# A change to a kernel

A Trainium2 kernel in raw Bass. Each change is traced through the code before it is run; then its result is given, and at the end why.

## The inputs

The reference program's inputs, by name, type and shape:

~~~text
L0_attn_x: float32 [4, 1024, 256]
L0_attn_w_qkv: float32 [6144, 256]
L0_attn_w_out: float32 [256, 2048]
L0_ffn_up_kernel: float32 [256, 1024]
L0_ffn_up_bias: float32 [1024]
L0_ffn_down_kernel: float32 [1024, 256]
L0_ffn_down_bias: float32 [256]
~~~

## The kernel

This version passes the check below. Parts that the changes do not touch are left out, as marked.

~~~python
import math
from contextlib import ExitStack
import numpy as np
import concourse.bass as bass
from concourse import mybir
F32 = mybir.dt.float32
F32R = mybir.dt.float32r
U32 = mybir.dt.uint32
ACT = mybir.ActivationFunctionType
ALU = mybir.AluOpType
AXX = mybir.AxisListType.X
BATCH, SEQ, DIM = 4, 1024, 256
HEADS, HEAD = 16, 128
FF = 1024
P = 128
TOK = BATCH * SEQ
TILES = TOK // P
BT = SEQ // P
CT = DIM // P
# ... lines 20 to 23 left out
HALF = SEQ // 2
PAIRS = BATCH * HEADS // 2
PAIRS_PER_SEQ = HEADS // 2
CHUNK = 2 * P
QUARTERS = SEQ // CHUNK
SEQ_CHUNKS = HEADS * QUARTERS
PAIR_GROUPS = 12
# ... lines 31 to 34 left out
MX_COLS = 2 * DIM * FF // P
ROUNDS = PAIRS // 2
SEQ_ROUNDS = PAIRS_PER_SEQ // 2
MX_STEP = MX_COLS // ROUNDS
LN_STEP = TILES // ROUNDS
MX_HALF = MX_COLS // 2
SPLIT = 2
def layer(nc, d):
    with ExitStack() as ctx:
        def sb(name, shape, dt=F32):
            return ctx.enter_context(nc.sbuf_tensor(name, shape, dt))
        def sem(name):
            return ctx.enter_context(nc.semaphore(name))
        def pb(name, shape):
            return ctx.enter_context(nc.psum_tensor(name, shape, F32))
        w_split = nc.dram_tensor("w_qkv_parts", [PAIRS_PER_SEQ, P, 2, CT, WCOLS], F32, kind="Internal").ap()
        wo_split = nc.dram_tensor("w_out_parts", [PAIRS_PER_SEQ, P, 2, 2, DIM], F32, kind="Internal").ap()
        ident = sb("ident", [P, P])
        cos = sb("cos", [P, SEQ])
        sin = sb("sin", [P, SEQ])
        seq_parts = sb("seq_parts", [P, BATCH, 2, CT, SEQ], F32R)
        x_hi, x_lo = seq_parts[:, 0, 0], seq_parts[:, 0, 1]
# ... lines 57 to 62 left out
        qk_hi, qk_lo = seq_parts[:, 1], seq_parts[:, 2]
        v_rows = sb("v_rows", [P, 2, BT - SPLIT, 2 * HEAD])
        v_hi = sb("v_hi", [P, 2, SPLIT, 2 * HEAD], F32R)
        p_hi = seq_parts[:, 3, 0].rearrange("p c s -> p (c s)")[:, 0:2 * SPLIT * CHUNK].rearrange(
            "p (s a j q) -> p s a j q", s=2, a=2 * QUADS, j=SPLIT)
        v_lo = seq_parts[:, 3, 1].rearrange("p c s -> p (c s)")[:, 0:4 * SPLIT * HEAD].rearrange(
            "p (b j d) -> p b j d", b=2, j=SPLIT)
        rope_a = sb("rope_a", [P, 2, HALF])
        rope_b = sb("rope_b", [P, 2, HALF])
        probs = sb("probs", [P, 4, SEQ])
# ... lines 73 to 79 left out
        inv_sum = sb("inv_sum", [P, 16])
        ln_x = sb("ln_x", [P, LN_STEP, DIM])
        ln_xn = sb("ln_xn", [P, LN_STEP, DIM])
        ln_hi = sb("ln_hi", [P, CT, LN_STEP * P], F32R)
        ln_lo = sb("ln_lo", [P, CT, LN_STEP * P], F32R)
        ln_mean = sb("ln_mean", [P, BT])
        ln_sq = sb("ln_sq", [P, BT])
        ln_var = sb("ln_var", [P, BT])
        ln_guess = sb("ln_guess", [P, BT])
        ln_step = sb("ln_step", [P, BT])
        ln_rstd = sb("ln_rstd", [P, BT])
        minus_half = sb("minus_half", [P, BT])
        mx_raw = sb("mx_raw", [P, MX_STEP])
        mx_abs = sb("mx_abs", [P, MX_STEP])
        mx_q = sb("mx_q", [P, MX_STEP])
        mx_amax = sb("mx_amax", [P, MX_STEP // BLOCK])
        mx_half = sb("mx_half", [P, MX_STEP // BLOCK])
        mx_inv = sb("mx_inv", [P, MX_STEP // BLOCK])
        mx_turned = sb("mx_turned", [P, MX_STEP])
        up_w = sb("up_w", [P, MX_COLS // 2], F32R)
        down_w = w_parts[:, :, :, :].rearrange("p a b c -> p (a b c)")[:, 0:MX_COLS // 2]
        g_full = probs[:, 0, :].rearrange("p (a b) -> p a b", a=2)
        g_hi, g_lo = (seq_parts[:, 3, part].rearrange("p c (a s) -> p (c a) s", a=2) for part in range(2))
        y_in = probs[:, 1:3, :].rearrange("p s (t c) -> p s t c", c=DIM)
        y_out = y[:, :, :].rearrange("p (s t) c -> p s t c", s=2)
        up_bias = sb("up_bias", [P, FT])
        down_bias = sb("down_bias", [P, DIM])
        s_ps = [pb(f"s_ps{i}", [P, SEQ]) for i in range(2)]
        slot_ps = pb("slot_ps", [P, 2, 512])
        up_ps = [s_ps[0][:, 0:HALF], s_ps[0][:, HALF:SEQ]]
        y_ps = [s_ps[1][:, :].rearrange("p (t c) -> p t c", c=DIM),
                slot_ps[:, :, :].rearrange("p a b -> p (a b)").rearrange("p (t c) -> p t c", c=DIM)]
        o_ps = pb("o_ps", [P, 512])
        w_ps = pb("w_ps", [P, 512])
        FIRST_BANKS = [s_ps[1][:, 0:512], s_ps[1][:, 512:1024], w_ps[:, :], o_ps[:, :], slot_ps[:, 0], slot_ps[:, 1],
# ... lines 115 to 121 stand in the diff
        w_ready = {k: sem(f"w_ready_{k}") for k in PARTS}
        w_stored = {k: sem(f"w_stored_{k}") for k in PARTS}
        wo_loaded = [sem(f"wo_loaded{i}") for i in range(2)]
        wo_hi_ready = [sem(f"wo_hi{i}") for i in range(2)]
        wo_ready = [sem(f"wo_ready{i}") for i in range(2)]
        wo_stored = [sem(f"wo_stored{i}") for i in range(2)]
        proj_ready = sem("proj_ready")
        rope_in = sem("rope_in")
        rope_step = {"pool": sem("rope_step"), "dve": sem("rope_step_dve")}
        rope_mult = sem("rope_mult")
        rope_sum = sem("rope_sum")
        rope_hi = sem("rope_hi")
        first_keys_pool = sem("first_keys_pool")
        first_qk_dve = sem("first_qk_dve")
        qk_ready = sem("qk_ready")
        v_ready = sem("v_ready")
        v_lo_ready = sem("v_lo_ready")
        p_hi_ready = sem("p_hi_ready")
        p_lo_ready = sem("p_lo_ready")
        scores_ready = sem("scores_ready")
        max_ready = sem("max_ready")
        probs_ready = sem("probs_ready")
        blocks_turned = sem("blocks_turned")
        keys_moved = [sem(f"keys_moved{n}") for n in range(4)]
        o_ready = sem("o_ready")
        o_hi_ready = sem("o_hi_ready")
        o_lo_ready = sem("o_lo_ready")
        inv_ready = sem("inv_ready")
        out_ready = sem("out_ready")
        y_added = sem("y_added")
        y_loaded = [sem(f"y_loaded{c}") for c in range(QUARTERS)]
        y_stored = sem("y_stored")
        ln_loaded = sem("ln_loaded")
        ln_sum_ready = sem("ln_sum_ready")
        ln_centred = sem("ln_centred")
# ... lines 157 to 174 left out
        mx_stored = sem("mx_stored")
        mx_w_loaded = [sem("up_w_loaded"), sem("down_w_loaded")]
        bias_loaded = sem("bias_loaded")
        seq_loaded = [None] + [sem(f"seq_loaded{b}") for b in range(1, BATCH)]
# ... lines 179 to 198 left out
        def group_at(k, slot, last):
# ... lines 200 to 202 left out
            ahead = k // 8 + (1 if k % 8 >= 2 else 0)
            if last and ahead > 1:
                return None
            return (*g, ahead)
# ... lines 207 to 213 left out
        def steps(eng, step):
            for k in range(PEELED):
                step(0, k, True, False)
            with eng.Fori(0, ROUNDS - 1) as i:
# ... lines 218 to 222 left out
            for k in range(PEELED, 18):
                step(ROUNDS - 1, k, False, True)
        def steps_splitting(eng, step):
# ... lines 226 to 237 left out
            for k in range(PEELED):
                step(SEQ_ROUNDS, k, False, False, False)
            with eng.Fori(SEQ_ROUNDS, ROUNDS - 1) as i:
                rounds(i, False)
            for k in range(PEELED, 18):
                step(ROUNDS - 1, k, False, True, False)
        GROUPS_FF = TOK // HALF
        GT = HALF // P
        FIRST_HALVES = (slice(0, BT // 2), slice(BT // 2, BT))
        LN_COLS = slice(0, LN_STEP)
        def ln_tile(i):
            return (i * LN_STEP + BT) % TILES
        @block.sync
        def _(sp):
            def load_part(p, pw, part, first=False):
                if not first:
                    sp.wait_ge(w_ready[part], p * 16)
                sp.dma_start(w_raw[:, :, PARTS[part]], d["w_qkv"][pw][:, :, PARTS[part]]).then_inc(w_loaded[part], 16)
            def load_wo(p, pw, h, first=False):
                if not first:
                    sp.wait_ge(wo_ready[h], p * 16)
                sp.dma_start(wo_raw[:, h, :], d["w_out"][pw][:, h, :]).then_inc(wo_loaded[h], 16)
            def store_part(p, part):
                sp.wait_ge(w_ready[part], (p + 1) * 16)
                sp.dma_start(w_split[p][:, :, :, PARTS[part]],
                             w_parts[:, :, :, PARTS[part]].bitcast(F32)).then_inc(w_stored[part], 16)
            def store_wo(p, h):
                sp.wait_ge(wo_ready[h], (p + 1) * 16)
                sp.dma_start(wo_split[p][:, h], wo_parts[:, h].bitcast(F32)).then_inc(wo_stored[h], 16)
            def reload_part(p, part):
                sp.wait_ge(w_stored[part], PAIRS_PER_SEQ * 16)
                sp.wait_ge(proj_ready, (p - 1) * PAIR_GROUPS + USED[part])
                sp.dma_start(w_parts[:, :, :, PARTS[part]].bitcast(F32),
                             w_split[p % PAIRS_PER_SEQ][:, :, :, PARTS[part]]).then_inc(w_ready[part], 16)
            def reload_wo(p, h):
# ... lines 273 to 282 stand in the diff
                sp.wait_ge(y_added, b * SEQ_CHUNKS + (SEQ_CHUNKS - QUARTERS + 1 + c))
                sp.dma_start(d["y"][:, bass.ds(b * BT + 2 * c, 2), :], y[:, 2 * c:2 * c + 2, :]).then_inc(y_stored, 16)
            def load_ln(i):
                sp.dma_start(ln_x[:, :, :], d["x"][:, bass.ds(ln_tile(i), LN_STEP), :]).then_inc(ln_loaded, 16)
            def load_mx(i):
                sp.dma_start(mx_raw[:, :], d["mx_rows"][:, bass.ds(i * MX_STEP, MX_STEP)]).then_inc(mx_loaded, 16)
            def store_ln(i):
                sp.wait_ge(ln_lo_ready, i + 1)
                tok = bass.ds(ln_tile(i) * P, LN_STEP * P)
                sp.dma_start(d["xnt"][0][:, :, tok], ln_hi[:, :, :].bitcast(F32)).then_inc(ln_stored, 16)
                sp.dma_start(d["xnt"][1][:, :, tok], ln_lo[:, :, :].bitcast(F32)).then_inc(ln_stored, 16)
            def store_mx(i):
                sp.wait_ge(mx_copied, i + 1)
                sp.dma_start(d["mx"][:, bass.ds(i * MX_STEP, MX_STEP)], mx_turned[:, :]).then_inc(mx_stored, 16)
            for c in range(QUARTERS):
                load_y(0, c)
            load_part(0, 0, "qk0", True)
            sp.dma_start(ident[:, :], d["ident"]).then_inc(ident_loaded, 16)
            load_part(0, 0, "v", True)
            for name, dst in (("cos", cos), ("sin", sin)):
                sp.dma_start(dst[:, :], d[name]).then_inc(const_loaded, 16)
            load_part(0, 0, "qk1", True)
            load_wo(0, 0, 0, True)
            load_wo(0, 0, 1, True)
            load_ln(0)
            load_mx(0)
            for part in ("qk0", "v", "qk1"):
                store_part(0, part)
                load_part(1, 1, part)
            store_wo(0, 0)
            load_wo(1, 1, 0)
            def move_tile(c, k, t):
                slot = k % 2
                sp.wait_ge(blocks_turned, c * 2 + t + 1)
                if t == 0 and c >= 2:
                    sp.wait_ge(o_ready, c - 1)
                for a in range(QUADS):
                    sp.dma_start(keys_first[:, slot, t * QUADS + a].rearrange("p j q -> p (j q)").bitcast(F32),
                                 turned_blocks[a * QUAD:(a + 1) * QUAD, slot, t].rearrange("p b j q -> p b (j q)")
                                 ).then_inc(keys_moved[k % 4], 16)
            def batch(b, first, last):
                for n in range(SEQ_CHUNKS):
                    p, j, k8 = b * PAIRS_PER_SEQ + n // 8, n // 8, n % 8
                    r, k = b * SEQ_ROUNDS + n // 16, n % 16
                    move_tile(b * SEQ_CHUNKS + n, n, 1)
                    if not first:
                        if 1 <= n <= QUARTERS:
                            sp.wait_ge(y_stored, (b - 1) * (QUARTERS * 16) + 16 * n)
# ... lines 331 to 341 stand in the diff
                        if k8 == at + 2 and p + 1 < PAIRS_PER_SEQ:
                            store_part(p + 1, part)
                            if p + 2 < PAIRS_PER_SEQ:
                                load_part(p + 2, p + 2, part)
                    if k8 == 3 and p >= PAIRS_PER_SEQ:
                        reload_wo(p, 1)
                    if k8 == 6 and PAIRS_PER_SEQ <= p + 1 < PAIRS:
                        reload_wo(p + 1, 0)
                    if k8 == 5 and p < PAIRS_PER_SEQ:
                        store_wo(p, 1)
                        if p + 1 < PAIRS_PER_SEQ:
                            load_wo(p + 1, p + 1, 1)
                    if k8 == 0 and 0 < p < PAIRS_PER_SEQ:
                        store_wo(p, 0)
                        if p + 1 < PAIRS_PER_SEQ:
                            load_wo(p + 1, p + 1, 0)
                    last_round = last and n // 16 == SEQ_ROUNDS - 1
                    if k == 7:
                        store_ln(r)
                        if not last_round:
                            load_ln(r + 1)
                    if k == 14:
                        store_mx(r)
                        if not last_round:
                            load_mx(r + 1)
# ... lines 367 to 381 stand in the diff
                                     d["mx"][:, MX_COLS - MX_STEP:]).then_inc(mx_w_loaded[1], 16)
                    if not (last and n == SEQ_CHUNKS - 1):
                        move_tile(b * SEQ_CHUNKS + n + 1, n + 1, 0)
            move_tile(0, 0, 0)
            batch(0, True, False)
            for b in range(1, BATCH - 1):
                batch(b, False, False)
            batch(BATCH - 1, False, True)
            def load_seq(b):
                for part in range(2):
                    sp.dma_start(seq_parts[:, b % 3, part].bitcast(F32),
                                 d["xnt"][part][:, :, b * SEQ:(b + 1) * SEQ]).then_inc(seq_loaded[b], 16)
            def load_rows(g, n):
                sp.dma_start(y_in[:, n], d["y"][:, bass.ds(g * GT, GT), :]).then_inc(y_in_loaded[n], 16)
            def store_rows(g, n):
                sp.wait_ge(rows_ready, (g + 1) * 2)
                sp.dma_start(d["out"][:, bass.ds(g * GT, GT), :], y_out[:, n]).then_inc(out_stored[n], 16)
            sp.wait_ge(scores_ready, TOK * HEADS // P)
            load_seq(1)
            load_seq(2)
            for c in range(QUARTERS):
                store_y(BATCH - 1, c)
            sp.wait_ge(blocks_turned, TOK * HEADS // P)
            for n in range(2):
                load_rows(n, n)
            sp.wait_ge(y_stored, BATCH * QUARTERS * 16)
            for g in range(GROUPS_FF):
                store_rows(g, g % 2)
                if g + 2 < GROUPS_FF:
                    load_rows(g + 2, g % 2)
                if g == 1:
                    sp.wait_ge(up_ready, 2 * FT)
                    load_seq(3)
            for n in range(2):
                sp.wait_ge(out_stored[n], 16 * (GROUPS_FF // 2))
        def rope_slot(p, m):
            if isinstance(p, int) and p == 0 and m in (2, 3):
                first_rows = turned_blocks[:, 1].rearrange("p t b j q -> p (t b j q)")[:, (m - 2) * SEQ:(m - 1) * SEQ]
                return first_rows[:, 0:HALF], first_rows[:, HALF:SEQ]
# ... lines 421 to 425 left out
        def rotate(eng, engine, p, part, n, name, before):
            m = qk_number(part, n)
            head, kind, half = qk_slot(part, n)
            cols = slice(half * HALF, (half + 1) * HALF)
            a, b = rope_slot(p, m)
            hi, lo = qk_hi[:, head, kind, cols], qk_lo[:, head, kind, cols]
# ... lines 432 to 437 left out
            engine.tensor_tensor(a, a, cos[:, cols], ALU.mult).then_inc(own, 1)
            engine.tensor_tensor(b, b, sin[:, cols], ALU.mult).then_inc(own, 1)
# ... lines 440 to 444 left out
            return engine.tensor_tensor(lo, total, hi.bitcast(F32), ALU.subtract)
# ... lines 446 to 448 left out
        def _(pool):
            def rotated_sum(p, part, n):
                m = qk_number(part, n)
                half = qk_slot(part, n)[2]
                cols = slice(half * HALF, (half + 1) * HALF)
                a, b = rope_a[:, m % 2, :], rope_b[:, m % 2, :]
                pool.wait_ge(rope_in, p * 8 + m + 1)
                nc.gpsimd.tensor_tensor(a, a, cos[:, cols], ALU.mult).then_inc(rope_mult, 1)
                nc.gpsimd.tensor_tensor(b, b, sin[:, cols], ALU.mult).then_inc(rope_mult, 1)
                pool.wait_ge(rope_mult, (p * 8 + m - FIRST_ROTATED) * 2 + 2)
                nc.gpsimd.tensor_tensor(a, a, b, ALU.add).then_inc(rope_sum, 1)
            def rotated_low(p, part, n):
                m = qk_number(part, n)
                head, kind, half = qk_slot(part, n)
                cols = slice(half * HALF, (half + 1) * HALF)
                pool.wait_ge(rope_hi, p * 8 + m - FIRST_ROTATED + 1)
                total, hi, lo = rope_a[:, m % 2, :], qk_hi[:, head, kind, cols], qk_lo[:, head, kind, cols]
                if kind == 1:
                    total, hi, lo = by_remainder(total), as_remainders(hi), as_remainders(lo)
                nc.gpsimd.tensor_tensor(lo, total, hi.bitcast(F32), ALU.subtract).then_inc(qk_ready, 1)
            def probs_low(c, k):
# ... lines 470 to 472 left out
                nc.gpsimd.tensor_tensor(low, low.bitcast(F32), p_hi[:, slot, :, :, :].bitcast(F32),
                                        ALU.subtract).then_inc(p_lo_ready, 1)
            def w_low(p, part):
                cols = PARTS[part]
                pool.wait_ge(w_hi_ready[part], p + 1)
                nc.gpsimd.tensor_tensor(w_lo[:, :, cols], w_raw[:, :, cols], w_hi[:, :, cols].bitcast(F32),
                                        ALU.subtract).then_inc(w_ready[part], 16)
            def wo_low(p, h):
                pool.wait_ge(wo_hi_ready[h], p + 1)
                nc.gpsimd.tensor_tensor(wo_lo[:, h, :], wo_raw[:, h, :], wo_hi[:, h, :].bitcast(F32),
                                        ALU.subtract).then_inc(wo_ready[h], 16)
# ... lines 484 to 499 left out
            def step(i, k, first, last, splitting):
# ... lines 501 to 505 left out
                k8 = k % 8
                p = i * 2 + k // 8
                more_pairs = not (last and k >= 8)
                more = splitting and not (isinstance(p, int) and p + 1 >= PAIRS_PER_SEQ)
                if not (first and k == 0):
                    probs_low(c - 1, k - 1)
                if k8 == 0:
# ... lines 513 to 516 left out
                if k8 == 1:
# ... lines 518 to 521 left out
                if k8 == 2:
                    rotated_low(p, "qk1", 3)
                if k8 == 3 and more_pairs:
                    rotated_sum(p + 1, "qk0", 0)
                if k8 == 4 and more_pairs:
                    rotated_low(p + 1, "qk0", 0)
                    rotated_sum(p + 1, "qk0", 1)
                if k8 == 5 and more_pairs:
                    rotated_low(p + 1, "qk0", 1)
                    rotated_sum(p + 1, "qk0", 2)
                if k8 == 6 and more_pairs:
# ... lines 533 to 535 left out
                if k8 == 7 and more_pairs:
# ... lines 537 to 539 left out
                if k8 == 0 and more:
                    w_low(p + 1, "qk0")
                if k8 == 2 and more:
                    w_low(p + 1, "v")
                if k8 == 3 and splitting:
                    wo_low(p, 1)
                if k8 == 4 and more:
                    w_low(p + 1, "qk1")
                if k8 == 6 and more:
# ... lines 549 to 558 left out
        def _(act):
            def w_high(p, part, first=False):
                cols = PARTS[part]
                act.wait_ge(w_loaded[part], (p + 1) * 16)
                if not first:
                    act.wait_ge(proj_ready, (p - 1) * 12 + USED[part])
                    act.wait_ge(w_stored[part], p * 16)
                nc.scalar.activation(w_hi[:, :, cols], w_raw[:, :, cols], ACT.Copy).then_inc(w_hi_ready[part], 1)
# ... lines 567 to 572 left out
            def take_group(p, place, part, n, parity, bank, first=False):
                act.wait_ge(proj_ready, p * 12 + place + 1)
# ... lines 575 to 592 left out
            def rotated_high(p, part, n):
                m = qk_number(part, n)
                head, kind, half = qk_slot(part, n)
                act.wait_ge(rope_sum, p * 8 + m - FIRST_ROTATED + 1)
                total, hi = rope_a[:, m % 2, :], qk_hi[:, head, kind, half * HALF:(half + 1) * HALF]
# ... lines 598 to 640 left out
            for n in range(4):
                act.wait_ge(first_turned, n + 1)
                c, cols = n % 2, slice((n // 2) * HALF, (n // 2 + 1) * HALF)
                nc.scalar.activation(x_hi[:, c, cols], s_ps[c][:, cols], ACT.Copy).then_inc(first_hi, 1)
            w_high(0, "qk1", True)
            wo_high(0, 0, True)
            for (place, part, n), bank in zip(FIRST_GROUPS, FIRST_BANKS):
                take_group(0, place, part, n, 0, bank, True)
            exponentials(0, 0, True)
            exponentials(1, 1, True)
            def step(i, k, first, last, splitting):
# ... lines 652 to 654 left out
                more = splitting and not (isinstance(p, int) and p + 1 >= PAIRS_PER_SEQ)
                more_pairs = not (last and k >= 8)
                tail = last and k >= 16
# ... lines 658 to 669 left out
                if k == 3 and not first:
                    act.wait_ge(ln_stored, i * 32)
                    act.wait_ge(mx_stored, i * 16)
                def take(slot, g):
                    take_group(i * 2 + g[3], *g[:3], g[3] % 2, slot_ps[:, slot])
                g_before = None if tail or (first and k == 0) else group_at(k - 1, 1, last)
# ... lines 676 to 681 left out
                if (k - 1, 1) == MX_SLOT:
                    act.wait_ge(mx_turned_ready, i + 1)
                    nc.scalar.activation(mx_turned[:, :], slot_ps[:, 1, 0:MX_STEP], ACT.Copy).then_inc(mx_copied, 1)
                if not tail:
# ... lines 686 to 691 left out
                    if not (last and k == 15):
# ... lines 693 to 695 left out
                    g = group_at(k, 0, last)
# ... lines 697 to 704 left out
                    if not (last and k == 15):
# ... lines 706 to 732 left out
        def _(dve):
# ... lines 734 to 746 left out
            def invert(c, k2):
                dve.wait_ge(probs_ready, c * 2 + 2)
                at = slice(k2 % 16, k2 % 16 + 2)
                nc.vector.reciprocal(inv_sum[:, at], row_sum[:, at]).then_inc(inv_ready, 1)
            def v_low(p, parity, n, bank):
                at = 2 * V_TILES[n]
                dve.wait_ge(v_ready, p * 4 + n + 1)
                nc.vector.tensor_tensor(v_lo[:, parity, at:at + 2, :], bank.rearrange("p (a b) -> p a b", a=2),
                                        v_hi[:, parity, at:at + 2, :].bitcast(F32), ALU.subtract).then_inc(v_lo_ready, 1)
            def low_out(c, slot):
                dve.wait_ge(o_hi_ready, c + 1)
                nc.vector.tensor_tensor(o_lo[:, slot, :], o_ps[:, 0:CHUNK], o_hi[:, slot, :].bitcast(F32),
                                        ALU.subtract).then_inc(o_lo_ready, 1)
            def add_out(c, k, b):
# ... lines 761 to 763 left out
                for n in range(2):
                    col = (2 * k + n) % 16
                    rows = y[:, 2 * (k % 4) + n, :]
                    last = nc.vector.scalar_tensor_tensor(rows, w_ps[:, n * DIM:(n + 1) * DIM], inv_sum[:, col:col + 1],
                                                          rows, ALU.mult, ALU.add)
                last.then_inc(y_added, 1)
# ... lines 770 to 786 left out
            def normalise(n, x, out, at):
                dve.wait_ge(ln_link, n * LN_OWN + 4)
                for t in range(at.start, at.stop):
                    last = nc.vector.tensor_scalar(out[:, t, :], x[:, t, :], ln_mean[:, t:t + 1], ln_rstd[:, t:t + 1],
                                                   ALU.add, ALU.mult)
                last.then_inc(ln_xn_ready, 1)
            blocks = lambda a: a[:, :].rearrange("p (a b) -> p a b", b=BLOCK)
            wide = lambda a: a[:, :].rearrange("p (a o) -> p a o", o=1).to_broadcast([P, MX_STEP // BLOCK, BLOCK])
# ... lines 795 to 815 left out
                    link(8, nc.vector.tensor_tensor(blocks(mx_abs), blocks(mx_abs), wide(mx_inv), ALU.mult))
                    link(9, nc.vector.tensor_scalar(mx_q[:, :], mx_abs[:, :], 5.0, 2.0, ALU.is_ge, ALU.mult))
                if part == 4:
                    link(10, at_least(3.5))
                if part == 5:
                    link(11, at_least(2.5))
                if part == 6:
                    link(12, nc.vector.tensor_scalar(mx_q[:, :], mx_q[:, :], 2.0, None, ALU.mult))
                if part == 7:
                    link(13, at_least(1.75))
                if part == 8:
                    link(14, at_least(1.25))
                if part == 9:
                    link(15, at_least(0.75))
                if part == 10:
                    nc.vector.tensor_scalar(mx_raw[:, :].bitcast(U32), mx_raw[:, :].bitcast(U32), 0x80000000, None,
                                            ALU.bitwise_and)
                if part == 11:
                    link(16, at_least(0.25))
                if part == 12:
                    link(17, nc.vector.tensor_tensor(blocks(mx_q), blocks(mx_q), wide(mx_half), ALU.mult))
                    nc.vector.tensor_tensor(mx_q[:, :].bitcast(U32), mx_raw[:, :].bitcast(U32), mx_q[:, :].bitcast(U32),
                                            ALU.bitwise_or).then_inc(mx_ready, 1)
            xn_first = probs[:, 0:2, :].rearrange("p a (b c) -> p (a b) c", c=DIM)
            for h, at in enumerate(FIRST_HALVES):
                dve.wait_ge(y_loaded[2 * h], 16)
                dve.wait_ge(y_loaded[2 * h + 1], 16)
                mean(h, y, at)
            variance(FIRST_HALVES[0], 0)
            newton(0, FIRST_HALVES[0])
            variance(FIRST_HALVES[1], BT // 2)
            normalise(0, y, xn_first, FIRST_HALVES[0])
            newton(1, FIRST_HALVES[1])
            normalise(1, y, xn_first, FIRST_HALVES[1])
            for n in range(4):
# ... lines 851 to 857 stand in the diff
            row_max(0, 0)
            row_max(1, 1)
            for (place, part, n), bank in zip(FIRST_GROUPS, FIRST_BANKS):
                if part == "v" and n in V_SPLIT:
                    v_low(0, 0, n, bank)
            turn(0, 0, 0, True)
            def step(i, k, first, last):
                c = i * 16 + k
                t = c * 2
                tail = last and k >= 16
                has_out = not (first and k < 2)
                if not tail:
                    turn(i, k, 1, first)
                if has_out:
                    low_out(c - 2, k % 2)
                g = None if tail or (first and k == 0) else group_at(k - 1, 1, last)
                if g and g[1] == "v" and g[2] in V_SPLIT:
                    v_low(i * 2 + g[3], g[3] % 2, g[2], slot_ps[:, 1])
                if (k - 1, 1) == LN_SLOT:
                    dve.wait_ge(ln_hi_ready, i + 1)
                    nc.vector.tensor_tensor(ln_lo[:, :, :], slot_ps[:, 1].rearrange("p (a b) -> p a b", a=CT),
                                            ln_hi[:, :, :].bitcast(F32), ALU.subtract).then_inc(ln_lo_ready, 1)
                if not tail and not (last and k == 15):
                    row_max(t + 2, 2 * k + 2)
                if k == 2:
                    variance(LN_COLS, i * LN_STEP + BT)
                if not tail and not (last and k == 15):
                    row_max(t + 3, 2 * k + 3)
                g = None if tail else group_at(k, 0, last)
                if g and g[1] == "v" and g[2] in V_SPLIT:
                    v_low(i * 2 + g[3], g[3] % 2, g[2], slot_ps[:, 0])
                if has_out:
                    invert(c - 2, 2 * k - 4)
                    add_out(c - 2, (k - 2) % 16, (i // 4) if k >= 2 else ((i - 1) // 4))
                if not tail and not (last and k == 15):
# ... lines 893 to 898 left out
                for part in MX_PARTS.get(k, ()):
                    if k < 15:
                        quantise(i, part)
                    elif not last:
                        quantise(i + 1, part)
            steps(dve, step)
            def split_gelu(g, f, first):
# ... lines 906 to 910 left out
                nc.vector.tensor_tensor(g_lo[:, f % 4, :], g_full[:, f % 2, :], g_hi[:, f % 4, :].bitcast(F32),
                                        ALU.subtract).then_inc(g_lo_ready, 1)
            def sum_rows(g, n, h, rounds):
                if h == 0:
                    dve.wait_ge(y_stored, BATCH * QUARTERS * 16)
# ... lines 916 to 919 left out
                rows = slice(2 * h, 2 * h + 2)
# ... lines 921 to 930 left out
            with dve.Fori(2, BATCH) as b:
                group(b, 0)
                group(b, 1)
            for h in range(2):
                sum_rows(GROUPS_FF - 1, 1, h, BATCH - 1)
        @block.tensor
        def _(pe):
# ... lines 938 to 942 left out
            def project(part, n, bank):
                if part == "v":
                    cols = PARTS["v"]
                    for t in range(2):
                        tile = 2 * V_TILES[n] + t
                        tok = slice(tile * P, (tile + 1) * P)
                        chain(bank[:, t * 256:(t + 1) * 256],
                              [term for c in range(CT) for term in
                               ((x_hi[:, c, tok], w_hi[:, c, cols]), (x_hi[:, c, tok], w_lo[:, c, cols]),
                                (x_lo[:, c, tok], w_hi[:, c, cols]))],
                              proj_ready if t == 1 else None)
                    return
                _, kind, half = qk_slot(part, n)
                col = PARTS[part].start + kind * HEAD
                cols, tok = slice(col, col + HEAD), slice(half * HALF, (half + 1) * HALF)
                chain(bank, [term for c in range(CT) for term in
                             ((w_hi[:, c, cols], x_hi[:, c, tok]), (w_hi[:, c, cols], x_lo[:, c, tok]),
                              (w_lo[:, c, cols], x_hi[:, c, tok]))], proj_ready)
            def bank_free(i, k, slot, first, last):
                for kk in (k - 1, k - 2, k - 3):
# ... lines 963 to 970 left out
                    g = group_at(kk % 16, slot, last and kk >= 0)
# ... lines 972 to 980 left out
            def scores(k2, p, tile_ready):
# ... lines 982 to 986 left out
                for h in range(2):
                    keys = slice(h * HALF, (h + 1) * HALF)
# ... lines 989 to 991 left out
            def values(i, k, first):
# ... lines 993 to 997 left out
                    pe.wait_ge(v_ready, p * 4 + 3)
                    pe.wait_ge(v_lo_ready, (p + 1) * len(V_SPLIT))
                parity, head, slot = (k // 8) % 2, (k // 4) % 2, k % 2
                cols = slice(head * HEAD, (head + 1) * HEAD)
                out = o_ps[:, 0:CHUNK]
                pe.wait_ge(p_hi_ready, c + 1)
                for kt in range(SPLIT):
                    nc.tensor.matmul(out, v_hi[:, parity, kt, cols], p_hi[:, slot, :, kt, :], start=(kt == 0), stop=False)
                    nc.tensor.matmul(out, v_lo[:, parity, kt, cols], p_hi[:, slot, :, kt, :], start=False, stop=False)
                pe.wait_ge(p_lo_ready, c + 1)
                for kt in range(SPLIT):
                    nc.tensor.matmul(out, v_hi[:, parity, kt, cols], keys_first[:, slot, :, kt, :], start=False, stop=False)
                if k % 8 == 0:
                    pe.wait_ge(v_ready, p * 4 + 4)
                for kt in range(SPLIT, BT):
                    last = nc.tensor.matmul(out, v_rows[:, parity, kt - SPLIT, cols], keys_first[:, slot, :, kt, :].bitcast(F32),
                                            start=False, stop=(kt == BT - 1))
                last.then_inc(o_ready, 1)
            def output(c, k, p, first):
                head, slot = (k // 4) % 2, k % 2
                pe.wait_ge(o_lo_ready, c + 1)
                if not first:
                    pe.wait_ge(y_added, c)
                else:
                    pe.wait_ge(v_lo_ready, len(V_SPLIT))
                if k % 4 == 0:
                    pe.wait_ge(wo_ready[head], (p + 1) * 16)
                for n in range(2):
                    rows = slice(n * P, (n + 1) * P)
                    chain(w_ps[:, n * DIM:(n + 1) * DIM],
                          ((o_hi[:, slot, rows], wo_hi[:, head, :]), (o_hi[:, slot, rows], wo_lo[:, head, :]),
                           (o_lo[:, slot, rows], wo_hi[:, head, :])), out_ready if n == 1 else None)
            down_blocks = down_w.rearrange("p (m f n) -> p m f n", m=CT, f=FT)
            seq_cols = seq_parts[:, :, :, :, :].rearrange("p b h c s -> p (b h c s)")
            def up(b, n, f):
# ... lines 1033 to 1040 stand in the diff
                    c, part = m // 2, m % 2
                    block_at = (2 * f + c) * P
                    at = (b % 3) * (2 * CT * SEQ) + ((part * CT + c) * SEQ + n * HALF)
                    ins = nc.tensor.matmul(up_ps[f % 2], up_w[:, block_at:block_at + P], seq_cols[:, at:at + HALF],
                                           start=(m == 0), stop=(m == 2 * CT - 1))
                ins.then_inc(up_ready, 1)
            def down(b, n, f):
                pe.wait_ge(g_lo_ready, (b * 2 + n) * FT + f + 1)
                if f == 0 and b > 0:
                    pe.wait_ge(rows_ready, (b * 2 + n - 1) * 2)
                for t in range(GT):
                    for m, part in enumerate((g_hi, g_lo)):
                        ins = nc.tensor.matmul(y_ps[n][:, t, :], part[:, f % 4, t * P:(t + 1) * P], down_blocks[:, :, f, :],
                                               start=(f == 0 and m == 0 and t % 2 == 0),
                                               stop=(f == FT - 1 and m == 1 and t % 2 == 1))
                ins.then_inc(down_ready, 1)
            pe.wait_ge(ident_loaded, 16)
            xn_first = probs[:, 0:2, :].rearrange("p a (b c) -> p (a b) c", c=DIM)
            for h in range(2):
                pe.wait_ge(ln_xn_ready, h + 1)
                for c in range(CT):
                    for j in range(4):
                        at = h * HALF + j * P
                        ins = nc.tensor.transpose(s_ps[c][:, at:at + P], xn_first[:, h * 4 + j, c * P:(c + 1) * P], ident[:, :])
                    ins.then_inc(first_turned, 1)
# ... lines 1066 to 1072 stand in the diff
                    pe.wait_ge(v_ready, 2)
                project(part, n, bank)
            pe.wait_ge(first_qk_dve, 2)
            pe.wait_ge(first_keys_pool, 1)
            scores(0, 0, False)
            scores(1, 0, False)
            def step(i, k, first, last):
                c = i * 16 + k
                t = c * 2
                tail = last and k >= 16
                def next_scores(n):
                    if last and k == 15:
                        return
                    k2 = 2 * k + 2 + n
                    pe.wait_ge(probs_ready, t + n + 1)
                    scores(k2, i * 2 + k2 // 16, k2 % 8 == 0 or (first and k2 == 4))
                def slot(n):
                    bank = slot_ps[:, n]
                    if (k, n) == LN_SLOT:
                        bank_free(i, k, n, first, last)
                        pe.wait_ge(ln_xn_ready, i + 3)
                        for m in range(CT * LN_STEP):
                            ins = nc.tensor.transpose(bank[:, m * P:(m + 1) * P],
                                                      ln_xn[:, m % LN_STEP, (m // LN_STEP) * P:(m // LN_STEP + 1) * P], ident[:, :])
                        ins.then_inc(ln_turned, 1)
                        return
                    if (k, n) == MX_SLOT:
                        bank_free(i, k, n, first, last)
                        pe.wait_ge(mx_ready, i + 1)
                        for m in range(MX_STEP // P):
                            ins = nc.tensor.transpose(bank[:, m * P:(m + 1) * P], mx_q[:, m * P:(m + 1) * P], ident[:, :])
                        ins.then_inc(mx_turned_ready, 1)
                        return
                    g = group_at(k, n, last)
                    if not g:
                        return
                    place, part, num, ahead = g
                    if first and k == 0:
                        if n == 0:
                            pe.wait_ge(v_ready, 1)
                        else:
                            pe.wait_ge(rope_in, 6)
                    else:
# ... lines 1116 to 1123 stand in the diff
                else:
                    next_scores(0)
                    slot(0)
                    next_scores(1)
                if not (first and k < 2):
                    output(c - 2, (k - 2) % 16, i * 2 + (k - 2) // 8, first and k == 2)
                if not tail:
                    slot(1)
                if not (first and k == 0) and not (last and k == 17):
                    values(i, k - 1, first)
            steps(pe, step)
            def group(b, n, final):
                for f in range(FT):
                    if f < FT - 2:
                        up(b, n, f + 2)
                    elif n == 0:
                        up(b, 1, f + 2 - FT)
# ... lines 1141 to 1147 stand in the diff
            pe.wait_ge(mx_copied, ROUNDS)
            for b in range(BATCH):
                group(b, 0, False)
                if b < BATCH - 1:
                    pe.wait_ge(seq_loaded[b + 1], 32)
                group(b, 1, b == BATCH - 1)
def _rope_tables():
    inv = (np.float32(1.0) / np.power(np.float32(10000.0), np.arange(0, HEAD, 2, dtype=np.float32) / np.float32(HEAD))).astype(np.float32)
    angle = (np.arange(SEQ, dtype=np.float32)[None, :] * inv[:, None]).astype(np.float32)
    cos, sin = np.cos(angle.astype(np.float64)), np.sin(angle.astype(np.float64))
    return np.concatenate([cos, cos]).astype(np.float32), np.concatenate([-sin, sin]).astype(np.float32)
def build(nc, ins, outs):
    d = dict(ins)
    d["xnt"] = nc.dram_tensor("xnt_parts", [2, P, CT, TOK], F32, kind="Internal").ap()
    d["mx"] = nc.dram_tensor("mx_blocks", [P, MX_COLS], F32, kind="Internal").ap()
    d["y"] = nc.dram_tensor("x_plus_attention", [P, TILES, DIM], F32, kind="Internal").ap()
    d["out"] = outs["out"].rearrange("(t p) c -> p t c", p=P)
    d["x"] = ins["x"].rearrange("(t p) c -> p t c", p=P)
    layer(nc, d)
def kernel(L0_attn_x, L0_attn_w_qkv, L0_attn_w_out, L0_ffn_up_kernel, L0_ffn_up_bias, L0_ffn_down_kernel, L0_ffn_down_bias):
    import concourse.bacc as bacc
    from concourse.bass_utils import run_bass_kernel_spmd
    A = np.ascontiguousarray
    cos, sin = _rope_tables()
    w = np.asarray(L0_attn_w_qkv).reshape(3, HEADS // 2, 2, HEAD, CT, P)
    cols = [w[0, :, 0], w[1, :, 0], w[0, :, 1], w[1, :, 1], w[2, :, 0], w[2, :, 1]]
    w_qkv = np.concatenate(cols, axis=1).transpose(0, 3, 2, 1)
    w_out = np.asarray(L0_attn_w_out).reshape(DIM, HEADS // 2, 2, HEAD).transpose(1, 3, 2, 0)
    arrays = {
        "x": A(np.asarray(L0_attn_x).reshape(TOK, DIM)),
        "w_qkv": A(w_qkv),
        "w_out": A(w_out),
        "mx_rows": A(np.concatenate([
            np.asarray(L0_ffn_up_kernel).T.reshape(FT, P, DIM).transpose(1, 0, 2).reshape(P, FT * DIM),
            np.asarray(L0_ffn_down_kernel).T.reshape(CT, P, FF).transpose(1, 0, 2).reshape(P, CT * FF)], axis=1)),
# ... lines 1183 to 1191 left out
    return r.results[0]["out_dram"].reshape(BATCH, SEQ, DIM)
~~~

## The check

Each version is built for the chip and then run in the instruction-level simulator with its race detector on. The run must end, and the outputs must be finite and agree with the reference within bounds. A version can fail by a data race, a semaphore race, a deadlock, NaN or inf, wrong values, a read of memory that it has not written, or a refusal by the build. The simulator fills memory that was never written with NaN and refuses most reads of bytes that still belong to an earlier tile. The race detector takes semaphore waits and drains, with what follows from them, as order. Queue order serves between TensorE's matmuls and transposes, except in the row-tile case below; on another engine it does not order a compute instruction's write after an earlier compute instruction's read, whatever the distance. It also counts as data races, when nothing orders them, two engines on one PSUM bank and 32-partition quadrant, reads included; two matmuls from different row tiles of one tiling mode into one bank and quadrant; and two Pool instructions in which different Q7 cores both read or both write the same 16 partitions, the cores being counted from each operand's start partition. A wait on an engine's compute instruction covers its earlier compute instructions. Most reads of SBUF or PSUM bytes last written under another tensor's name are refused, padding included.

## Change 1, to the kernel above

~~~diff
--- before.py
+++ after.py
@@ -115,7 +115,7 @@
                        w_ps[:, :], o_ps[:, :], slot_ps[:, 1]]
         const_loaded = sem("const_loaded")
         ident_loaded = sem("ident_loaded")
-        x_ready = sem("x_ready")
+        x_ready = [sem(f"x_ready{h}") for h in range(2)]
         PARTS = {"qk0": slice(0, 256), "qk1": slice(256, 512), "v": slice(512, 768)}
         w_loaded = {k: sem(f"w_loaded_{k}") for k in PARTS}
         w_hi_ready = {k: sem(f"w_hi_{k}") for k in PARTS}
@@ -273,10 +273,9 @@
                 sp.wait_ge(wo_stored[h], PAIRS_PER_SEQ * 16)
                 sp.wait_ge(out_ready, p * 8 - (4 if h == 0 else 0))
                 sp.dma_start(wo_parts[:, h].bitcast(F32), wo_split[p % PAIRS_PER_SEQ][:, h]).then_inc(wo_ready[h], 16)
-            def load_x(b):
-                cols = bass.ds(b * SEQ, SEQ)
-                sp.dma_start(x_hi[:, :, :].bitcast(F32), d["xnt"][0][:, :, cols]).then_inc(x_ready, 16)
-                sp.dma_start(x_lo[:, :, :].bitcast(F32), d["xnt"][1][:, :, cols]).then_inc(x_ready, 16)
+            def load_x(b, half, part):
+                cols, from_cols = slice(half * HALF, (half + 1) * HALF), bass.ds(b * SEQ + half * HALF, HALF)
+                sp.dma_start(seq_parts[:, 0, part, :, cols].bitcast(F32), d["xnt"][part][:, :, from_cols]).then_inc(x_ready[half], 16)
             def load_y(b, c):
                 sp.dma_start(y[:, 2 * c:2 * c + 2, :], d["x"][:, bass.ds(b * BT + 2 * c, 2), :]).then_inc(y_loaded[c], 16)
             def store_y(b, c):
@@ -331,11 +330,17 @@
                             load_y(b, n - 1)
                         if n < QUARTERS:
                             store_y(b - 1, n)
-                    if k8 == 1:
-                        if j == PAIRS_PER_SEQ - 1 and not last:
+                    if j == PAIRS_PER_SEQ - 1 and not last:
+                        if k8 == 0:
                             sp.wait_ge(ln_stored, (b + 1) * (SEQ_ROUNDS * 32))
+                            sp.wait_ge(proj_ready, (b + 1) * (PAIRS_PER_SEQ * PAIR_GROUPS) - 2)
+                            load_x(b + 1, 0, 0)
+                        if k8 == 1:
+                            load_x(b + 1, 0, 1)
                             sp.wait_ge(proj_ready, (b + 1) * (PAIRS_PER_SEQ * PAIR_GROUPS))
-                            load_x(b + 1)
+                            load_x(b + 1, 1, 0)
+                        if k8 == 2:
+                            load_x(b + 1, 1, 1)
                     for at, part in ((0, "qk0"), (2, "v"), (4, "qk1")):
                         if k8 == at and PAIRS_PER_SEQ <= p + 1 < PAIRS:
                             reload_part(p + 1, part)
@@ -367,15 +372,21 @@
                     if last_round and k == 10:
                         sp.dma_start(up_bias[:, :], d["up_bias"]).then_inc(bias_loaded, 16)
                         sp.dma_start(down_bias[:, :], d["down_bias"].to_broadcast([P, DIM])).then_inc(bias_loaded, 16)
-                    if last_round and k == 11:
+                    if last_round and k in (6, 8):
+                        h = (k - 6) // 2
+                        if h == 0:
+                            sp.wait_ge(mx_stored, (ROUNDS - 1) * 16)
+                        sp.dma_start(up_w[:, h * (MX_HALF // 2):(h + 1) * (MX_HALF // 2)].bitcast(F32),
+                                     d["mx"][:, h * (MX_HALF // 2):(h + 1) * (MX_HALF // 2)]).then_inc(mx_w_loaded[0], 16)
+                    if last_round and k == 10:
                         sp.wait_ge(proj_ready, PAIRS * PAIR_GROUPS)
                         sp.wait_ge(ln_stored, ROUNDS * 32)
-                        load_x(0)
-                    if last_round and k == 12:
-                        sp.wait_ge(mx_stored, (ROUNDS - 1) * 16)
-                        sp.dma_start(up_w[:, :].bitcast(F32), d["mx"][:, 0:MX_HALF]).then_inc(mx_w_loaded[0], 16)
-                        sp.dma_start(down_w[:, 0:MX_HALF - MX_STEP].bitcast(F32),
-                                     d["mx"][:, MX_HALF:MX_COLS - MX_STEP]).then_inc(mx_w_loaded[1], 16)
+                    if last_round and 10 <= k < 14:
+                        load_x(0, (k - 10) // 2, k % 2)
+                    if last_round and k in (13, 14):
+                        cols = slice(0, MX_HALF // 2) if k == 13 else slice(MX_HALF // 2, MX_HALF - MX_STEP)
+                        sp.dma_start(down_w[:, cols].bitcast(F32),
+                                     d["mx"][:, MX_HALF + cols.start:MX_HALF + cols.stop]).then_inc(mx_w_loaded[1], 16)
                     if last_round and k == 15:
                         sp.wait_ge(mx_stored, ROUNDS * 16)
                         sp.dma_start(down_w[:, MX_HALF - MX_STEP:].bitcast(F32),
@@ -851,7 +862,7 @@
                 dve.wait_ge(first_hi, n + 1)
                 c, cols = n % 2, slice((n // 2) * HALF, (n // 2 + 1) * HALF)
                 nc.vector.tensor_tensor(x_lo[:, c, cols], s_ps[c][:, cols], x_hi[:, c, cols].bitcast(F32),
-                                        ALU.subtract).then_inc(x_ready, 8)
+                                        ALU.subtract).then_inc(x_ready[n // 2], 16)
             dve.wait_ge(const_loaded, 32)
             rotate(dve, nc.vector, 0, "qk0", 0, "dve", 0).then_inc(first_qk_dve, 1)
             rotate(dve, nc.vector, 0, "qk0", 2, "dve", 1).then_inc(first_qk_dve, 1)
@@ -1033,8 +1044,9 @@
                 if b == 0 and n == 0 and f < 2:
                     if f == 0:
                         pe.wait_ge(probs_ready, TOK * HEADS // P - 1)
-                        pe.wait_ge(mx_w_loaded[0], 16)
-                        pe.wait_ge(x_ready, (BATCH + 1) * 32)
+                        pe.wait_ge(mx_w_loaded[0], 32)
+                        pe.wait_ge(x_ready[0], (BATCH + 1) * 32)
+                        pe.wait_ge(x_ready[1], (BATCH + 1) * 32)
                 else:
                     pe.wait_ge(gelu_ready, b * 2 * FT + n * FT + f - 1)
                 for m in range(2 * CT):
@@ -1066,7 +1078,7 @@
             for m, ((place, part, n), bank) in enumerate(zip(FIRST_GROUPS, FIRST_BANKS)):
                 pe.wait_ge(w_ready[part], 16)
                 if m < 2:
-                    pe.wait_ge(x_ready, 16 * (m + 1))
+                    pe.wait_ge(x_ready[m], 32)
                 if m in (6, 7):
                     pe.wait_ge(rope_in, m - 3)
                 if m == 8:
@@ -1116,8 +1128,8 @@
                         bank_free(i, k, n, first, last)
                     if num == 0:
                         pe.wait_ge(w_ready[part], (i * 2 + ahead + 1) * 16)
-                    if place == 0 and ahead == 2:
-                        pe.wait_ge(x_ready, ((i + 1) // 4 + 1) * 32)
+                    if place < 2 and ahead == 2:
+                        pe.wait_ge(x_ready[place], ((i + 1) // 4 + 1) * 32)
                     project(part, num, bank)
                 if tail:
                     up(0, 0, k - 16)
@@ -1141,7 +1153,7 @@
                     elif not final:
                         up(b + 1, 0, f + 2 - FT)
                     down(b, n, f)
-            pe.wait_ge(mx_w_loaded[1], 32)
+            pe.wait_ge(mx_w_loaded[1], 48)
             pe.wait_ge(probs_ready, TOK * HEADS // P)
             pe.wait_ge(rope_in, PAIRS * 8)
             pe.wait_ge(v_ready, PAIRS * 4)
~~~

### Trace

1. The hunks, in order.
 - `x_ready` becomes a list of two semaphores.
 - `load_x(b)` becomes `load_x(b, half, part)`, one DMA over `seq_parts[:, 0, part, :, cols]`.
 - Batch loads spread over `k8` 0, 1, 2 of the last pair, with a first wait at the pair end minus 2.
 - Tail: two `up_w` loads at k 6 and 8, four `load_x(0, ..)` at k 10 to 13, `down_w` at k 13 and 14.
 - DVE: `x_lo` increments `x_ready[n // 2]` by 16.
 - PE: waits in `up`, in the first groups, in `slot` and before `group` are retuned.

2. Constants: PAIRS = 32, ROUNDS = 16, SEQ_ROUNDS = 4, SEQ_CHUNKS = 64, PAIR_GROUPS = 12, MX_COLS = 4096, MX_STEP = 256, MX_HALF = 2048, LN_STEP = 2, HALF = 512.

3. Start. DVE n = 0, 1 have cols 0:512 for c = 0, 1 and raise `x_ready[0]` to 32; n = 2, 3 raise `x_ready[1]` to 32. PE m = 0 waits `x_ready[0]` at 32, m = 1 waits `x_ready[1]` at 32. The old waits of 16 and 32 with increments of 8 marked the same two points. Bank check: m = 0 writes `s_ps[1][:, 0:512]`, last read by DVE n = 1; m = 1 writes `s_ps[1][:, 512:1024]`, last read by n = 3. Both are covered. The ACT write of `x_hi` is covered through `first_hi`, which DVE waits on.

4. Semaphore totals. Each half gets 32 from DVE, then 32 for each of batches 1, 2, 3, then 32 for the reload of batch 0: 160. `up` waits (BATCH + 1) * 32 = 160 on both. `slot` at i = 0 waits (1 // 4 + 1) * 32 = 32; at i = 3, 64; at i = 7, 96; at i = 11, 128. They match. Two DMAs share one semaphore; the Trainium skill's DMA page warns that a partial count does not say which bytes landed. Each wait asks for the sum of both DMAs, so no other DMA can supply it early: the next batch's loads follow a `proj_ready` count reached only after the groups that waited.

5. Does place 0 read only half 0? The `qk_slot` definition is left out. The first score needs keys in both halves and one query half: DVE rotates `qk0` 0 and 2, Pool one, under `first_keys_pool`. That fits n = 0, 1 as key halves 0 and 1. The old first wait at m = 0 admitted only half 0, in agreement if that first group is `qk0` 0. Place 1 runs after both waits, and all later places follow it on PE, so only place 0 depends on this. The printed lines favour half 0.

6. The early overwrite. At n = 56 SP waits `proj_ready` at (b + 1) * 96 - 2, then `load_x(b + 1, 0, 0)` writes half 0. Do the last two groups of the pair read only half 1? The place table is left out, but the first groups can be partly rebuilt. m = 6 and 7 reuse banks of m = 2 and 3 after `rope_in` 3 and 4, so m = 0 to 3 are rotated groups. m = 8 waits `v_ready` 2 for the bank of m = 5, so m = 4 and 5 are v. Slot 1 at step 0 waits `rope_in` 6, so two more rotated groups are among m = 6 to 8, the third being v.

7. In pair 0 this leaves three groups for k = 0 and 1: `qk1` 2, `qk1` 3 and v 3. `rotated_low(p, "qk1", 3)` stands at `k8 == 2`, and `values` asks for the fourth v only late (`v_ready, p * 4 + 4`). That suggests `qk1` 2 comes first of the three, leaving `qk1` 3 (half 1) and v 3. Whether v 3 is in half 1 depends on `V_TILES[3]`, which is left out. `output` for the first chunk waits on `v_lo_ready` before it writes `w_ps`, so the split v group is probably m = 6, the third v. So `V_TILES[2]` is 0, and v 3 is one of tiles pairs 1, 2, 3; only 1 would overlap half 0. No printed line shows a conflict. This stays the open risk.

8. Half 1 is written after the full count, `proj_ready` at (b + 1) * 96, at n = 57; part 1 at n = 58 follows on the same SP program. `proj_ready` rises on the last matmul of a group, and a wait on it covers earlier PE reads. The source rows: `ln_stored` at (b + 1) * 128 counts four rounds of 32. The fourth `store_ln` is issued at k = 7, n = 55, before n = 56. Both stores of each round are in the count.

9. Can SP block itself? At n = 56 it has issued `move_tile(56, 1)`, with `move_tile(57, 0)` still behind the wait. Groups with `k % 8` of 0 or 1 belong to the current pair, so all are done by PE step 57, slot 1. Step 57 needs tiles moved for chunk 56 only, in `values(56)` after its slots. Thus both `proj_ready` waits can be met, the second before `move_tile(58, 0)`, which is needed by `values(58)` at step 59.

10. PE step 58, slot 1 may wait `x_ready[1]`, whose last load comes at SP n = 58 after `move_tile(58, 1)`. That waits for `turn(58, 1)`, first in DVE step 58. Its scores were issued in PE step 57, and its softmax work needs nothing of PE step 58. `move_tile(58, 0)` needs `o_ready` 57, the end of PE step 57. No cycle. `reload_part(p + 1, "qk0")` and `store_wo(7, 0)` come later at n = 56, yet neither is needed before step 58.

11. The tail, `up_w`. At k = 6 SP waits `mx_stored` at 15 * 16 = 240; fifteen stores were issued by k = 14 of the previous round. Chunks 0:1024 and 1024:2048 lie in rounds 0 to 7. `up_w` is a buffer of its own. Two increments make 32, the wait in `up`.

12. `load_x(0, ..)`: k 10, 11, 12, 13 give (0,0), (0,1), (1,0), (1,1). Before them SP waits `proj_ready` 384 and `ln_stored` 512. The last projections end by step 57, and the last `store_ln` was issued at k = 7, so both are reachable at n = 58. Wrapped tiles 0 to 7 are stored in rounds 12 to 15.

13. `down_w` shares `w_parts`. Chunks 0:1024 and 1024:1792 at k = 13, 14 follow the wait for 384 at k = 10, after every projection read. Source columns 2048:3840 lie in rounds 8 to 14, covered by 240. The last 256 columns keep their own wait at k = 15, after `store_mx` at k = 14. Three DMAs give 48, as PE waits. The removed k = 12 wait on `mx_stored` reappears at k = 6.

14. Operands: each side of the new load is [128, CT, 512], with a contiguous last dim, partitions in dim 0, viewed as F32 on both sides. Legal. No SBUF is added, only one semaphore.

15. Weighing. Counts, order and progress close. The riskiest access is the half-0 load behind `(b + 1) * (PAIRS_PER_SEQ * PAIR_GROUPS) - 2`: it is closed only if the last two places are half-1 groups, which the rotation order supports, and otherwise it would be a data race. The forecast is a pass.

Verdict before the run: it passes the check (chance of passing: 77 in 100).

### Result

The version passed the check. It also gave the right result on a Trainium2 chip.

## Why change 1 passed

A near version failed with a semaphore race:

~~~text
SemaphoreRace: PE (I-8946) waits for semaphore $102 x_ready >= 96, which can be met by SP (I-881) (incremented it to 96) and also by SP (I-883) (incremented it to 112): on hardware the wait may pass after either.
~~~

From that version to this one:

~~~diff
--- before.py
+++ after.py
@@ -116,5 +116,5 @@
         const_loaded = sem("const_loaded")
         ident_loaded = sem("ident_loaded")
-        x_ready = sem("x_ready")
+        x_ready = [sem(f"x_ready{h}") for h in range(2)]
         PARTS = {"qk0": slice(0, 256), "qk1": slice(256, 512), "v": slice(512, 768)}
         w_loaded = {k: sem(f"w_loaded_{k}") for k in PARTS}
@@ -276,5 +276,5 @@
             def load_x(b, half, part):
                 cols, from_cols = slice(half * HALF, (half + 1) * HALF), bass.ds(b * SEQ + half * HALF, HALF)
-                sp.dma_start(seq_parts[:, 0, part, :, cols].bitcast(F32), d["xnt"][part][:, :, from_cols]).then_inc(x_ready, 16)
+                sp.dma_start(seq_parts[:, 0, part, :, cols].bitcast(F32), d["xnt"][part][:, :, from_cols]).then_inc(x_ready[half], 16)
             def load_y(b, c):
                 sp.dma_start(y[:, 2 * c:2 * c + 2, :], d["x"][:, bass.ds(b * BT + 2 * c, 2), :]).then_inc(y_loaded[c], 16)
@@ -863,5 +863,5 @@
                 c, cols = n % 2, slice((n // 2) * HALF, (n // 2 + 1) * HALF)
                 nc.vector.tensor_tensor(x_lo[:, c, cols], s_ps[c][:, cols], x_hi[:, c, cols].bitcast(F32),
-                                        ALU.subtract).then_inc(x_ready, 16)
+                                        ALU.subtract).then_inc(x_ready[n // 2], 16)
             dve.wait_ge(const_loaded, 32)
             rotate(dve, nc.vector, 0, "qk0", 0, "dve", 0).then_inc(first_qk_dve, 1)
@@ -1046,5 +1046,6 @@
                         pe.wait_ge(probs_ready, TOK * HEADS // P - 1)
                         pe.wait_ge(mx_w_loaded[0], 32)
-                        pe.wait_ge(x_ready, (BATCH + 1) * 64)
+                        pe.wait_ge(x_ready[0], (BATCH + 1) * 32)
+                        pe.wait_ge(x_ready[1], (BATCH + 1) * 32)
                 else:
                     pe.wait_ge(gelu_ready, b * 2 * FT + n * FT + f - 1)
@@ -1078,5 +1079,5 @@
                 pe.wait_ge(w_ready[part], 16)
                 if m < 2:
-                    pe.wait_ge(x_ready, 32 * (m + 1))
+                    pe.wait_ge(x_ready[m], 32)
                 if m in (6, 7):
                     pe.wait_ge(rope_in, m - 3)
@@ -1129,5 +1130,5 @@
                         pe.wait_ge(w_ready[part], (i * 2 + ahead + 1) * 16)
                     if place < 2 and ahead == 2:
-                        pe.wait_ge(x_ready, ((i + 1) // 4) * 64 + 32 * (place + 1))
+                        pe.wait_ge(x_ready[place], ((i + 1) // 4 + 1) * 32)
                     project(part, num, bank)
                 if tail:
~~~

The riskiest point is the wait before place 0 of the next sequence. At `k8 == 1` SP issues `load_x(b + 1, 0, 1)`, waits only on `proj_ready`, and issues `load_x(b + 1, 1, 0)`, so DMAs of both halves can be in flight together.

In the near version all shared one `x_ready`. DVE left it at 4 × 16 = 64, and the first three loads take it to 80, 96 and 112. PE waited for `((i + 1) // 4) * 64 + 32 * (place + 1)`, which is 96 at i = 3, place 0. The message names SP I-881 (to 96) and SP I-883 (to 112); these are likely half 0's second load and half 1's first. Increments from the half-1 load could stand in for missing half-0 ones.

`.then_inc(x_ready[half], 16)` prevents this. The wait on `x_ready[place]` for 64 needs DVE's 32 plus both half-0 loads in full. The next increments of that semaphore come only behind a later `proj_ready` count, which the waiting groups must first reach.

The deciding rule is in the message, and the Trainium skill's DMA page says the same: two DMAs in flight on one semaphore can satisfy a wait before the earlier one has landed.

The trace in hindsight. The forecast was right. Step 4 decided it: each wait asks for the sum of both DMAs of its half, and later loads are held by `proj_ready`. That removes the hazard the near version met.

Steps 5 to 7 rested on left-out tables (`qk_slot`, `V_TILES`, the group places) and partly on a guess. The clean run settles, for the race detector, the doubt kept in steps 7 and 15: loading half 0 two groups early behind `- 2` conflicts with no read. The same clean run settles step 5: place 0 is served by half 0, since a read of half 1 behind `x_ready[0]` alone would be a data race.

To carry over. When one load is cut into DMAs that consumers await separately, check that each wait counts every increment on its semaphore that is ordered neither after the wait nor after the increments that the wait counts. If a later part's DMA is ordered after neither for an earlier part's wait, the parts need separate semaphores or an added order.
